# A change to a kernel

A Trainium2 kernel in raw Bass. Each change is traced through the code before it is run; then its result is given, and at the end why.

## The inputs

The reference program's inputs, by name, type and shape:

~~~text
x: float32 [4, 512, 256]
ctx_1024: float32 [4, 512, 256]
L0_xattn_Wq: float32 [256, 256]
L0_xattn_bq: float32 [256]
L0_xattn_Wk: float32 [256, 256]
L0_xattn_bk: float32 [256]
L0_xattn_Wv: float32 [256, 256]
L0_xattn_bv: float32 [256]
L0_xattn_Wo: float32 [256, 256]
L0_xattn_bo: float32 [256]
L0_ffn_w1: float32 [1024, 256]
L0_ffn_b1: float32 [1024]
L0_ffn_w2: float32 [256, 1024]
L0_ffn_b2: float32 [256]
~~~

## The kernel

This version passes the check below. Parts that the changes do not touch are left out, as marked.

~~~python
from contextlib import ExitStack
import numpy as np
import concourse.bass as bass
import concourse.mybir as mybir
F32 = mybir.dt.float32
BF16 = mybir.dt.bfloat16
I16 = mybir.dt.int16
I32 = mybir.dt.int32
ALU = mybir.AluOpType
ACT = mybir.ActivationFunctionType
AX = mybir.AxisListType
P = 128
NB, L, D = 4, 512, 256
H, DK = 16, 16
FF = 1024
NA = L // P
NC = D // P
NK = FF // P
TOPK = 6
NG = 2
GR = NB // NG * H
RE_E, IM_E, RE_O, IM_O = range(4)
NPART = 6
EPS = 1e-5
ABSENT = -3.0e38
SLOT = {0: 0, 3: 1, 2: 2, 1: 3}
# ... lines 27 to 32 left out
    def cos(f, n):
        return np.cos(theta * (np.multiply.outer(f, n) % L))
    def sin(f, n):
        return np.sin(theta * (np.multiply.outer(f, n) % L))
# ... lines 37 to 43 left out
    def im_even(n):
        rows = -c_even * sin(even, n)
        rows[0] = np.cos(np.pi * n) / L
        return rows
# ... lines 48 to 55 left out
def build(nc, x, ctx, wq_t, wkv_t, wo_t, bq, bkv, bo, w1_t, b1, w2_t, b2, c_forward, c_signal, c_eye, c_parts, out):
    es = ExitStack()
    with es:
        def sb(name, shape, dt=F32):
            return es.enter_context(nc.sbuf_tensor(name, shape, dt))
        def sem(name):
            return es.enter_context(nc.semaphore(name))
# ... lines 63 to 171 left out
        psum = es.enter_context(nc.psum_tensor("psum", [P, 8, L], F32))
        def bank(i):
            return psum[:, i, :]
        K_BANKS, Q_BANKS, A_BANKS = 0, 4, 6
        I_BANKS, O_BANKS, X_BANKS = 6, 2, 4
        M_BANKS = (A_BANKS, 0)
        G_BANKS = (3, 1)
        H_BANKS, Y_BANKS, T_BANKS = 0, 4, 6
        def tile(m, j, back):
            return m - (back - j + NA - 1) // NA, (j - back) % NA, m * NA + (j - back)
        ROUNDED, TURNED, COPIED, SUMMED, FINISHED = 2, 3, 4, 5, 6
        def needed(count):
            return not isinstance(count, int) or count > 0
        def t_bank(i):
            return bank(T_BANKS + i).bitcast(BF16)
        def x_bank(i):
            return bank(X_BANKS + i).bitcast(BF16)
        def rows(g):
            return slice(g * GR, (g + 1) * GR)
        s = {}
        for name in ("c_fwd_in", "wq_in", "wkv_in", "bias_in", "late_in", "b1_in", "b1_step", "b1_made", "s_full_made", "s_hi_made", "s_part_made", "s_mid_made", "aug_made", "w1_in", "w2_in", "x_in0", "x_in1", "x_in2", "x_in3", "c_in0", "c_in1", "c_in2", "c_in3",
                     "consts", "zeros_made", "stats_made", "mv_made", "rstd_t", "rstd_made", "xn_made", "x_sum_made", "xs_made",
                     "c_sum_made", "cs_made", "spec_done", "spec_copied", "q_done", "kv_done", "kv_copied",
                     "bkv_made", "kv_biased", "q_biased", "prod_made", "prod_used", "res_made",
                     "wabs_made", "wtot_made", "wmean_made", "wdeq_made", "wscale_made", "w_step", "w_quantised",
                     "cross_a", "cross_made", "corr_done", "corr_even_copied", "corr_made", "max_made", "neg_made", "sent_made",
                     "rest_made", "exp_made", "mask_made", "gsum_made", "grec_made", "g_made", "g_t_done", "g_t_copied",
                     "g_sum_made", "gs_made", "g_f_done", "g_f_copied", "g_ready",
                     "m_ab", "out_re_made", "m_cd", "out_im_made", "at_done", "pm_copied", "at_used",
                     "stats2_made", "mv2_made", "xc_made", "xmax_made", "xv_made", "xve_made", "xr_made", "xraw_made", "xm_made", "xinv_made", "xscale_made", "xround", "xq_made", "b2_added",
                     "xt_done", "xt_copied", "h_done", "hid_made", "hss_made", "hmax_made", "hms_made", "hr_made", "hr127_made", "hm_made", "hinv_made", "hdeq_made",
                     "hscale_made", "hround", "hq_made", "ht_done", "ht_copied", "y_done", "y_made",
                     "stored"):
            s[name] = sem(name)
        x_v = x.rearrange("b (a p) d -> p b a d", p=P)
        ctx_v = ctx.rearrange("b (a p) d -> p b a d", p=P)
        out_v = out.rearrange("b (a p) d -> p b a d", p=P)
        def by_heads(ap):
            return ap.rearrange("p f (h d) -> p f h d", d=DK)
        block = es.enter_context(nc.Block())
        @block.sync
        def _(sp):
            sp.dma_start(ctx_in[:, 0], ctx_v[:, 0]).then_inc(s["c_in0"], 16)
            sp.dma_start(forward[:], c_forward).then_inc(s["c_fwd_in"], 16)
            sp.dma_start(res[:, 0], x_v[:, 0]).then_inc(s["x_in0"], 16)
            sp.dma_start(wkv[:], wkv_t.rearrange("(c p) n -> p c n", p=P)).then_inc(s["wkv_in"], 16)
            sp.dma_start(wq[:], wq_t.rearrange("(c p) n -> p c n", p=P)).then_inc(s["wq_in"], 16)
            sp.dma_start(bq_row[:], bq.unsqueeze(0)).then_inc(s["bias_in"], 16)
            sp.dma_start(bkv_row[:], bkv.unsqueeze(0)).then_inc(s["bias_in"], 16)
            sp.dma_start(bo_all[:], bo.partition_broadcast(P)).then_inc(s["bias_in"], 16)
            sp.dma_start(b1_all[:], b1.partition_broadcast(NPART)).then_inc(s["b1_in"], 16)
            sp.dma_start(parts[:], c_parts).then_inc(s["b1_in"], 16)
            sp.dma_start(res[:, 1], x_v[:, 1]).then_inc(s["x_in1"], 16)
            sp.dma_start(ctx_in[:, 1], ctx_v[:, 1]).then_inc(s["c_in1"], 16)
            sp.dma_start(res[:, 2], x_v[:, 2]).then_inc(s["x_in2"], 16)
            sp.dma_start(w1f[:].rearrange("p (c n) -> p c n", c=NC), w1_t.rearrange("(c p) n -> p c n", p=P)).then_inc(s["w1_in"], 16)
            sp.dma_start(w2f[:].rearrange("p (c n) -> p c n", c=NK), w2_t.rearrange("(c p) n -> p c n", p=P)).then_inc(s["w2_in"], 16)
            sp.dma_start(res[:, 3], x_v[:, 3]).then_inc(s["x_in3"], 16)
            sp.dma_start(eye[:], c_eye).then_inc(s["late_in"], 16)
            sp.dma_start(to_signal[:], c_signal).then_inc(s["late_in"], 16)
            sp.dma_start(wo[:], wo_t.rearrange("(c p) n -> p c n", p=P)).then_inc(s["late_in"], 16)
            sp.dma_start(b2_all[:], b2.partition_broadcast(P)).then_inc(s["late_in"], 16)
            for n in (2, 3):
                sp.wait_ge(s["cs_made"], n - 1)
                sp.dma_start(ctx_in[:, n % 2], ctx_v[:, n]).then_inc(s[f"c_in{n}"], 16)
            with sp.Fori(0, NB) as m:
                for j in range(NA):
                    sp.wait_ge(s["y_made"], m * NA + (j + 1))
                    sp.dma_start(out_v[:, m, j], res[:, m, j]).then_inc(s["stored"], 16)
            sp.wait_ge(s["stored"], 16 * NA * NB)
        LATE = 4 * 16
        @block.tensor
        def _(pe):
            def spectrum(dst, even, odd, c, done):
                cols = slice(c * P, (c + 1) * P)
                parts = dst.rearrange("q (k f) -> q k f", k=4)
                pe.matmul(parts[:, 0:2, 0:64], even[:, 0, cols], forward[:, 0:128].rearrange("p (k f) -> p k f", k=2),
                          start=True, stop=False)
                pe.matmul(parts[:, 0:2, 64:128], even[:, 1, cols], forward[:, 128:256].rearrange("p (k f) -> p k f", k=2),
                          start=False, stop=False)
                pe.matmul(dst[:, 256:512], odd[:, 0, cols], forward[:, 256:512], start=False, stop=False)
                pe.matmul(dst[:, 256:512], odd[:, 1, cols], forward[:, 512:768], start=False, stop=True).then_inc(done, 1)
            def keep_busy(b, count):
                for _ in range(count):
                    pe.matmul(bank(b), zeros[:, 0:P], zeros[:], start=True, stop=True)
            pe.wait_ge(s["zeros_made"], 1)
            keep_busy(K_BANKS, 12)
            pe.wait_ge(s["c_fwd_in"], 16)
            def transform(n, before_kv=None, after_kv=None, after_q=None):
                for k in range(2):
                    even, odd, made = ((c_even, c_odd, s["cs_made"]), (x_even, x_odd, s["xs_made"]))[k]
                    pe.wait_ge(made, n + 1)
                    for c in range(NC):
                        if n or k:
                            pe.wait_ge(s["spec_copied"], n * 4 + (2 * k + c - 1))
                        if (n, k) == (3, 0):
                            pe.wait_ge(s["corr_made"], 1)
                        spectrum(bank(A_BANKS + c), even, odd, c, s["spec_done"])
                    if k == n == 0:
                        kv_spectra(0, 0)
                        kv_spectra(0, 1)
                if before_kv:
                    before_kv()
                if n:
                    kv_spectra(n, 0)
                if after_kv:
                    pe.wait_ge(s["spec_copied"], n * 4 + 4)
                    after_kv()
                q_spectra(n, 0)
                if after_q:
                    after_q()
                if n:
                    kv_spectra(n, 1)
                q_spectra(n, 1)
            def kv_spectra(n, fam):
                if fam == 0:
                    pe.wait_ge(s["wkv_in"], 16)
                    pe.wait_ge(s["spec_copied"], n * 4 + 2)
                for part in range(2):
                    ft = 2 * fam + part
                    if n:
                        pe.wait_ge(s["kv_copied"], n * 4 - 3 + ft)
                    for c in range(NC):
                        mm = pe.matmul(bank(K_BANKS + ft), c_f[:, c, ft * P:(ft + 1) * P], wkv[:, c, :],
                                       start=(c == 0), stop=(c == NC - 1))
                    mm.then_inc(s["kv_done"], 1)
            def q_spectra(n, fam):
                if fam == 0:
                    pe.wait_ge(s["wq_in"], 16)
                    pe.wait_ge(s["spec_copied"], n * 4 + 4)
                if n:
                    pe.wait_ge(s["prod_used"], n * 2 - 1 + fam)
                for part in range(2):
                    ft = 2 * fam + part
                    for c in range(NC):
                        mm = pe.matmul(psum[:, Q_BANKS + fam, part * D:(part + 1) * D], x_f[:, c, ft * P:(ft + 1) * P],
                                       wq[:, c, :], start=(c == 0), stop=(c == NC - 1))
                mm.then_inc(s["q_done"], 1)
            def correlate(g):
                pe.wait_ge(s["cross_made"], g * 4 + 4)
                pe.wait_ge(s["late_in"], LATE)
                if g:
                    pe.wait_ge(s["kv_copied"], 4 * NB)
                for fam in range(2):
                    for part in range(2):
                        ft = 2 * fam + part
                        mm = pe.matmul(psum[0:GR, M_BANKS[g] + 1 - fam, 0:2 * P], cross[:, ft, rows(g)], to_signal[:, ft, :],
                                       start=(part == 0), stop=(part == 1))
                    mm.then_inc(s["corr_done"], 1)
            def turn_g(g):
                pe.wait_ge(s["g_made"], g + 1)
                if g == 0:
                    pe.wait_ge(s["kv_copied"], 4 * (NB - 1))
                for a in range(NA):
                    mm = pe.transpose(psum[:, G_BANKS[g], a * GR:(a + 1) * GR], chosen[:, a * P:(a + 1) * P], eye[0:GR, 0:GR])
                mm.then_inc(s["g_t_done"], 1)
            def spectrum_g(g):
                pe.wait_ge(s["gs_made"], g * 2 + 2)
                gf = psum[:, M_BANKS[g], 0:4 * GR].rearrange("p (k n) -> p k n", k=4)
                r = rows(g)
                for part in range(2):
                    pe.matmul(gf[0:64, part, :], forward[:, part * 64:(part + 1) * 64], g_even[:, 0, r], start=True, stop=True)
                    pe.matmul(gf[64:128, part, :], forward[:, 128 + part * 64:128 + (part + 1) * 64], g_even[:, 1, r], start=True, stop=True)
                for part in range(2):
                    pe.matmul(gf[:, 2 + part, :], forward[:, 256 + part * P:256 + (part + 1) * P], g_odd[:, 0, r], start=True, stop=False)
                    mm = pe.matmul(gf[:, 2 + part, :], forward[:, 512 + part * P:512 + (part + 1) * P], g_odd[:, 1, r], start=False, stop=True)
                mm.then_inc(s["g_f_done"], 1)
            transform(0)
            transform(1)
            transform(2, after_q=lambda: correlate(0))
            transform(3, before_kv=lambda: turn_g(0), after_kv=lambda: spectrum_g(0))
            def inverse(n, c):
                if c == 0:
                    pe.wait_ge(s["out_re_made"], n + 1)
                    pe.wait_ge(s["out_im_made"], n + 1)
                if n:
                    pe.wait_ge(s["at_used"], n * 4 + (c - 3))
                else:
                    pe.wait_ge(s["g_f_copied"], 2)
                for ft in range(4):
                    fam, part = divmod(ft, 2)
                    mm = pe.matmul(psum[:, I_BANKS + c, fam * D:(fam + 1) * D], out_f[:, fam, part, c * P:(c + 1) * P],
                                   to_signal[:, ft, :], start=(ft == 0), stop=(ft == 3))
                mm.then_inc(s["at_done"], 1)
            def project(n, half):
                if half == 0:
                    pe.wait_ge(s["at_used"], n * 4 + 2)
                for k in range(2):
                    a = 2 * half + k
                    for c in range(NC):
                        mm = pe.matmul(psum[:, O_BANKS + half, k * D:(k + 1) * D], out_t[:, c, SLOT[a], :], wo[:, c, :],
                                       start=(c == 0), stop=(c == NC - 1))
                mm.then_inc(s["at_done"], 1)
            def turn_x(n):
                pe.wait_ge(s["aug_made"], n + 1)
                pe.wait_ge(s["xq_made"], n + 1)
                if n:
                    pe.wait_ge(s["xt_copied"], n * 2)
                t = x_bank(0).rearrange("p (a c r) -> p a c r", a=NA, c=NC)
                for a in range(NA):
                    for c in range(NC):
                        pe.transpose(t[:, a, c, :], xq[:, a, c * P:(c + 1) * P], eye16[:])
                for a in range(NA):
                    mm = pe.transpose(x_bank(1)[0:NPART, a * P:(a + 1) * P], aug[:, a, :], eye16[:])
                mm.then_inc(s["xt_done"], 1)
            inverse(0, 0)
            inverse(0, 1)
            correlate(1)
            project(0, 0)
            project(0, 1)
            inverse(1, 0)
            inverse(1, 1)
            turn_g(1)
            keep_busy(X_BANKS, 4)
            spectrum_g(1)
            project(1, 0)
            project(1, 1)
            pe.wait_ge(s["consts"], 3)
            for n in (2, 3):
                inverse(n, 0)
                inverse(n, 1)
                keep_busy(M_BANKS[1], 5)
                project(n, 0)
                project(n, 1)
                turn_x(n - 2)
            def up(m, j):
                _, _, t = tile(m, j, 0)
                if j == 0:
                    pe.wait_ge(s["xt_copied"], m * 2 + 2)
                if needed(t - 1):
                    pe.wait_ge(s["hid_made"], t - 1)
                for half in range(2):
                    cols = slice(half * L, (half + 1) * L)
                    dst = bank(H_BANKS + 2 * (j % 2) + half)
                    for c in range(NC):
                        pe.matmul(dst, xq_t[:, m, j, c, :], w1q[:, c, cols], start=(c == 0), stop=False)
                    mm = pe.matmul(dst, aug_t[:, m, j, :], b1_rows[:, cols], start=False, stop=True)
                mm.then_inc(s["h_done"], 1)
            def turn_h(m, j):
                m, j, t = tile(m, j, TURNED)
                pe.wait_ge(s["hq_made"], t + 1)
                if needed(t - 1):
                    pe.wait_ge(s["ht_copied"], t - 1)
                for k in range(NK):
                    mm = pe.transpose(t_bank(j % 2)[:, k * P:(k + 1) * P], hq[:, j % 2, k * P:(k + 1) * P], eye16[:])
                mm.then_inc(s["ht_done"], 1)
            def down(m, j):
                m, j, t = tile(m, j, SUMMED)
                pe.wait_ge(s["ht_copied"], t + 1)
                if needed(t - 1):
                    pe.wait_ge(s["y_made"], t - 1)
                for k in range(NK):
                    mm = pe.matmul(psum[:, Y_BANKS + j % 2, 0:D], hq_t[:, j % 2, k, :], w2q[:, k, :],
                                   start=(k == 0), stop=(k == NK - 1))
                mm.then_inc(s["y_done"], 1)
            pe.wait_ge(s["w_quantised"], 2)
            pe.wait_ge(s["b1_made"], 1)
            for m in (0, 1):
                for j in range(NA):
                    if (m, j) == (0, 1):
                        pe.wait_ge(s["at_used"], 4 * NB)
                    up(m, j)
                    if (m, j) == (0, 2):
                        keep_busy(T_BANKS + 1, 6)
                        turn_x(2)
                    if (m, j) == (1, 0):
                        turn_x(3)
                    if (m, j) == (1, 1):
                        pe.wait_ge(s["xt_copied"], 2 * NB)
                    if NA * m + j >= SUMMED:
                        down(m, j)
                    if NA * m + j >= TURNED:
                        turn_h(m, j)
            with pe.Fori(2, NB) as m:
                for j in range(NA):
                    up(m, j)
                    down(m, j)
                    turn_h(m, j)
            for j in range(SUMMED):
                down(NB, j)
                if j < TURNED:
                    turn_h(NB, j)
        @block.scalar
        def _(act):
            def copy_spectra(n, k):
                for c in range(NC):
                    act.wait_ge(s["spec_done"], n * 4 + (2 * k + c + 1))
                    act.copy((c_f, x_f)[k][:, c, :], bank(A_BANKS + c)).then_inc(s["spec_copied"], 1)
            def copy_kv(n, ft):
                act.wait_ge(s["kv_done"], n * 4 + (ft + 1))
                act.copy(kv_f[:, n, ft, :], bank(K_BANKS + ft)).then_inc(s["kv_copied"], 1)
            def exponents(g):
                act.wait_ge(s["neg_made"], g + 1)
                act.wait_ge(s["corr_made"], g + 1)
                act.activation(expd[:], corr[:, 0:L], ACT.Exp, bias=neg_top[:, 0:1], scale=1.0 / DK).then_inc(s["exp_made"], 1)
            def copy_corr_even(g):
                act.wait_ge(s["corr_done"], g * 2 + 1)
                act.copy(corr_even[:], psum[0:GR, M_BANKS[g] + 1, 0:2 * P]).then_inc(s["corr_even_copied"], 1)
            def copy_g(g):
                act.wait_ge(s["g_t_done"], g + 1)
                act.copy(g_t[:, :, rows(g)], psum[:, G_BANKS[g], 0:NA * GR].rearrange("p (a n) -> p a n", a=NA)).then_inc(s["g_t_copied"], 1)
            act.wait_ge(s["consts"], 1)
            act.activation(warm[:], half_neg[:, 0:1], ACT.Exp)
            for n in range(NB):
                copy_spectra(n, 0)
                if n:
                    copy_spectra(n, 1)
                if n == 3:
                    copy_g(0)
                for ft in range(4):
                    if (n, ft) == (2, 2):
                        copy_corr_even(0)
                    copy_kv(n, ft)
                if n == 0:
                    copy_spectra(n, 1)
                if n == 2:
                    exponents(0)
            def inverse_copy(n, c):
                act.wait_ge(s["at_done"], n * 4 + (c + 1))
                act.copy(pm[:, c], psum[:, I_BANKS + c, 0:2 * P]).then_inc(s["pm_copied"], 1)
            def centre(n):
                act.wait_ge(s["mv2_made"], n + 1)
                if n:
                    act.wait_ge(s["xround"], n)
                for a in range(NA):
                    ins = act.activation(xc[:, a, :], res[:, n, a, :], ACT.Identity, bias=mv[:, a, 0:1], scale=-1.0)
                ins.then_inc(s["xc_made"], 1)
            def copy_x(n):
                act.wait_ge(s["xt_done"], n + 1)
                act.copy(aug_t[:, n].rearrange("k a r -> k (a r)").bitcast(I32), x_bank(1)[0:NPART, 0:NA * P].bitcast(I32)).then_inc(s["xt_copied"], 1)
                act.copy(xq_t[:, n].rearrange("p a c r -> p (a c r)").bitcast(I32), x_bank(0).bitcast(I32)).then_inc(s["xt_copied"], 1)
            inverse_copy(0, 0)
            inverse_copy(0, 1)
            copy_corr_even(1)
            exponents(1)
            act.activation(warm[:], half_neg[:, 0:1], ACT.Gelu)
            inverse_copy(1, 0)
            inverse_copy(1, 1)
            copy_g(1)
            centre(0)
            inverse_copy(2, 0)
            inverse_copy(2, 1)
            centre(1)
            copy_x(0)
            inverse_copy(3, 0)
            inverse_copy(3, 1)
            centre(2)
            copy_x(1)
            def gelu(m, j):
                _, _, t = tile(m, j, 0)
                act.wait_ge(s["h_done"], t + 1)
                if needed(t - 3):
                    act.wait_ge(s["hq_made"], t - 3)
                hb = psum[:, H_BANKS + 2 * (j % 2):H_BANKS + 2 * (j % 2) + 2, :].rearrange("p k n -> p (k n)")
                act.activation(hid[j], hb, ACT.Gelu, scale=xdeq[:, m, j:j + 1]).then_inc(s["hid_made"], 1)
            def square(m, j):
                _, _, t = tile(m, j, 0)
                act.wait_ge(s["hid_made"], t + 1)
                act.activation(hsquare, hid[j], ACT.Square, scale=FF ** -0.5, accum_out=hss[:, j:j + 1]).then_inc(s["hss_made"], 1)
            def copy_h(m, j):
                m, j, t = tile(m, j, COPIED)
                act.wait_ge(s["ht_done"], t + 1)
                if needed(t - 1):
                    act.wait_ge(s["y_done"], t - 1)
                act.copy(hq_t[:, j % 2].rearrange("p k r -> p (k r)").bitcast(I32), t_bank(j % 2).bitcast(I32)).then_inc(s["ht_copied"], 1)
            for m in (0, 1):
                for j in range(NA):
                    gelu(m, j)
                    if NA * m + j >= COPIED:
                        copy_h(m, j)
                    if (m, j) == (1, 0):
                        copy_x(3)
                    if (m, j) == (0, 2):
                        centre(3)
                    square(m, j)
                    if (m, j) == (0, 2):
                        copy_x(2)
            with act.Fori(2, NB) as m:
                for j in range(NA):
                    gelu(m, j)
                    copy_h(m, j)
                    square(m, j)
            for j in range(COPIED):
                copy_h(NB, j)
        @block.vector
        def _(dve):
            def normalise(n, between=None):
                for a in range(NA):
                    ins = dve.bn_stats(stats[:, a, :], res[:, n, a, :])
                ins.then_inc(s["stats_made"], 1)
                dve.wait_ge(s["stats_made"], n + 1)
                for a in range(NA):
                    ins = dve.bn_aggr(mv[:, a, :], stats[:, a, :])
                ins.then_inc(s["mv_made"], 1)
                if between:
                    between()
                dve.wait_ge(s["rstd_made"], n + 1)
                for a in range(NA):
                    ins = dve.tensor_scalar(xn[:, a, :], res[:, n, a, :], mv[:, a, 0:1], rstd[:, a:a + 1], ALU.subtract, ALU.mult)
                ins.then_inc(s["xn_made"], 1)
            def combine_x(n):
                dve.wait_ge(s["xn_made"], n + 1)
                dve.tensor_tensor(x_sum[:], xn[:, 0:2, :], xn[:, 2:4, :], ALU.add).then_inc(s["x_sum_made"], 1)
                if n:
                    dve.wait_ge(s["spec_done"], n * 4)
                dve.tensor_tensor(x_odd[:], xn[:, 0:2, :], xn[:, 2:4, :], ALU.subtract)
                dve.wait_ge(s["x_sum_made"], n + 1)
                dve.tensor_tensor(x_even[:, 0, :], x_sum[:, 0, :], x_sum[:, 1, :], ALU.add)
                dve.tensor_tensor(x_even[:, 1, :], x_sum[:, 0, :], x_sum[:, 1, :], ALU.subtract).then_inc(s["xs_made"], 1)
            def multiply(n):
                for fam in range(2):
                    q = psum[:, Q_BANKS + fam, :].rearrange("p (k d) -> p k d", k=2)
                    k_re, k_im = kv_f[:, n, 2 * fam, 0:D], kv_f[:, n, 2 * fam + 1, 0:D]
                    dve.wait_ge(s["q_done"], n * 2 + (fam + 1))
                    if fam == 0:
                        dve.scalar_tensor_tensor(q[0:1, 0, :], bq_row[:], float(L), q[0:1, 0, :], ALU.mult, ALU.add).then_inc(s["q_biased"], 1)
                        dve.wait_ge(s["kv_biased"], n + 1)
                        dve.wait_ge(s["q_biased"], n + 1)
                    dve.wait_ge(s["kv_copied"], n * 4 + (2 * fam + 2))
                    dve.tensor_tensor(prod[:, 0:2, :], q, kv_f[:, n, 2 * fam:2 * fam + 2, 0:D], ALU.mult)
                    dve.tensor_tensor(prod[:, 2, :], q[:, 1, :], k_re, ALU.mult)
                    dve.tensor_tensor(prod[:, 3, :], q[:, 0, :], k_im, ALU.mult).then_inc(s["prod_made"], 1)
                    dve.wait_ge(s["prod_made"], n * 2 + (fam + 1))
                    dve.tensor_reduce(prod_sum[:, fam, :, bass.ds(n * H, H)], prod[:].rearrange("p k (h d) -> p k h d", d=DK),
                                      AX.X, ALU.add).then_inc(s["prod_used"], 1)
                    dve.wait_ge(s["prod_used"], n * 2 + (fam + 1))
            dve.memset(zeros[:], 0.0).then_inc(s["zeros_made"], 1)
            dve.memset(half_neg[:], -0.5)
            dve.memset(eps[:], EPS)
            dve.memset(eps1[:], 1.0 + EPS)
            dve.memset(eps2[:], EPS * EPS)
            dve.memset(c127[:], 127.0)
            dve.memset(ones[:], 1.0)
            dve.memset(one_neg[:], -1.0).then_inc(s["consts"], 1)
            dve.memset(corr[:, L:L + 2], ABSENT).then_inc(s["consts"], 1)
            def sum_weights():
                for k, (w, arrived) in enumerate(((w1f, s["w1_in"]), (w2f, s["w2_in"]))):
                    dve.wait_ge(arrived, 16)
                    dve.tensor_reduce(wsum[:, k:k + 1], w[:], AX.X, ALU.add, apply_absolute_value=True).then_inc(s["wabs_made"], 1)
            def quantise_weights():
                dve.wait_ge(s["wtot_made"], 1)
                dve.tensor_scalar(wmean[:], wtot[:], 1.0 / (D * FF), 1e-5, ALU.mult, ALU.max).then_inc(s["wmean_made"], 1)
                dve.wait_ge(s["wmean_made"], 1)
                dve.tensor_scalar(wdeq[:], wmean[:], 1.0 / 127.0, None, ALU.mult).then_inc(s["wdeq_made"], 1)
                dve.wait_ge(s["wdeq_made"], 1)
                dve.reciprocal(winv[:], wdeq[:, 0:1])
                dve.reciprocal(wscale[:], wmean[:]).then_inc(s["wscale_made"], 1)
                dve.wait_ge(s["wscale_made"], 1)
                for k, (w, wq_) in enumerate(((w1f, w1q), (w2f, w2q))):
                    dve.tensor_scalar(wround, w[:], wscale[:, k:k + 1], 1.0, ALU.mult, ALU.min).then_inc(s["w_step"], 1)
                    dve.wait_ge(s["w_step"], k + 1)
                    dve.tensor_scalar(wq_[:].rearrange("p c n -> p (c n)"), wround, -1.0, None, ALU.max).then_inc(s["w_quantised"], 1)
                    dve.wait_ge(s["w_quantised"], k + 1)
            def part_b1():
                dve.wait_ge(s["b1_in"], 32)
                dve.tensor_copy(b1_part[:], b1_all[:]).then_inc(s["b1_step"], 1)
                dve.wait_ge(s["b1_step"], 1)
                dve.scalar_tensor_tensor(b1_all[:], b1_part[:], parts[:, 0:1], b1_all[:], ALU.mult, ALU.add).then_inc(s["b1_step"], 1)
            def part_b1_again():
                dve.wait_ge(s["b1_step"], 2)
                dve.tensor_copy(b1_part[:], b1_all[:]).then_inc(s["b1_step"], 1)
                dve.wait_ge(s["b1_step"], 3)
                dve.scalar_tensor_tensor(b1_rows[:], b1_part[:], parts[:, 1:2], b1_all[:], ALU.mult, ALU.add).then_inc(s["b1_made"], 1)
            def cross_spectra(g):
                r = rows(g)
                e_re, e_im = cross[:, RE_E:RE_O + 1:2, r], cross[:, IM_E:IM_O + 1:2, r]
                dve.tensor_tensor(e_re, prod_sum[:, :, 0, r], prod_sum[:, :, 1, r], ALU.add).then_inc(s["cross_made"], 1)
                dve.tensor_tensor(e_im, prod_sum[:, :, 2, r], prod_sum[:, :, 3, r], ALU.subtract).then_inc(s["cross_made"], 1)
                dve.wait_ge(s["cross_made"], g * 4 + 2)
                dve.tensor_copy(cross[0:1, RE_E, r], prod_sum[0:1, 0, 0, r]).then_inc(s["cross_made"], 1)
                dve.tensor_copy(cross[0:1, IM_E, r], prod_sum[0:1, 0, 1, r]).then_inc(s["cross_made"], 1)
            def choose(g):
                dve.wait_ge(s["corr_even_copied"], g + 1)
                dve.wait_ge(s["corr_done"], g * 2 + 2)
                even = corr_even[:].rearrange("n (a t) -> n a t", a=2)
                odd = psum[0:GR, M_BANKS[g], 0:2 * P].rearrange("n (a t) -> n a t", a=2)
                delays = corr[:, 0:L].rearrange("n (a t) -> n a t", a=NA)
                dve.tensor_tensor(delays[:, 0:4:3], even, odd, ALU.add)
# ... lines 650 to 660 left out
            def weigh(g):
                dve.wait_ge(s["mask_made"], g + 1)
                dve.wait_ge(s["exp_made"], g + 1)
                dve.tensor_tensor_reduce(out=expd[:], in0=expd[:], in1=rest[:, 0:L], scale=1.0, scalar=0.0,
                                         op0=ALU.mult, op1=ALU.add, accum_out=gsum[:]).then_inc(s["gsum_made"], 1)
                dve.wait_ge(s["gsum_made"], g + 1)
                dve.reciprocal(grec[:], gsum[:]).then_inc(s["grec_made"], 1)
                dve.wait_ge(s["grec_made"], g + 1)
                dve.tensor_scalar(chosen[:], expd[:], grec[:, 0:1], None, ALU.mult).then_inc(s["g_made"], 1)
            def combine_g(g):
                r = rows(g)
                dve.wait_ge(s["g_t_copied"], g + 1)
                dve.tensor_tensor(g_sum[:, :, r], g_t[:, 0:2, r], g_t[:, 2:4, r], ALU.add).then_inc(s["g_sum_made"], 1)
                dve.tensor_tensor(g_odd[:, :, r], g_t[:, 0:2, r], g_t[:, 2:4, r], ALU.subtract).then_inc(s["gs_made"], 1)
                dve.wait_ge(s["g_sum_made"], g + 1)
                dve.tensor_tensor(g_even[:, 0, r], g_sum[:, 0, r], g_sum[:, 1, r], ALU.add)
                dve.tensor_tensor(g_even[:, 1, r], g_sum[:, 0, r], g_sum[:, 1, r], ALU.subtract).then_inc(s["gs_made"], 1)
            def copy_g_spectrum(g):
                r = rows(g)
                dve.wait_ge(s["g_f_done"], g + 1)
                gf = psum[:, M_BANKS[g], 0:4 * GR].rearrange("p (f k n) -> p f k n", f=2, k=2)
                dve.tensor_copy(g_re[:, :, r], gf[:, :, 0, :]).then_inc(s["g_f_copied"], 1)
                dve.tensor_copy(g_im[:, :, r], gf[:, :, 1, :]).then_inc(s["g_f_copied"], 1)
                dve.wait_ge(s["g_f_copied"], g * 2 + 2)
                dve.tensor_copy(g_rx[:, :, r], g_re[:, :, r]).then_inc(s["g_ready"], 1)
                dve.wait_ge(s["g_ready"], g * 3 + 1)
                dve.tensor_copy(g_rx[0:1, 0, r], g_im[0:1, 0, r]).then_inc(s["g_ready"], 1)
                dve.wait_ge(s["g_ready"], g * 3 + 2)
                dve.memset(g_im[0:1, 0, r], 0.0).then_inc(s["g_ready"], 1)
            def g_of(g, n):
                return g[:, :, bass.ds(n * H, H)].unsqueeze(3).broadcast_to([P, 2, H, DK])
            def v_of(n, part):
                return by_heads(kv_f[:, n, part:part + 3:2, D:2 * D])
            def out_re_products(n):
                if n % (NB // NG) == 0:
                    dve.wait_ge(s["g_ready"], n // (NB // NG) * 3 + 3)
                if n:
                    dve.wait_ge(s["out_re_made"], n)
                dve.tensor_tensor(by_heads(m_a[:]), v_of(n, 0), g_of(g_re, n), ALU.mult)
                dve.tensor_tensor(by_heads(m_b[:]), v_of(n, 1), g_of(g_im, n), ALU.mult).then_inc(s["m_ab"], 1)
            def out_re(n):
                dve.wait_ge(s["m_ab"], n + 1)
                if n:
                    dve.wait_ge(s["at_done"], n * 4 - 2)
                dve.tensor_tensor(out_f[:, :, 0, :], m_a[:], m_b[:], ALU.subtract).then_inc(s["out_re_made"], 1)
            def inverse_out(n, c):
                dve.wait_ge(s["pm_copied"], n * 2 + (c + 1))
                odd = psum[:, I_BANKS + c, 2 * P:4 * P]
                dve.tensor_tensor(out_t[:, c, 0:2].rearrange("p a t -> p (a t)"), pm[:, c], odd, ALU.add)
                dve.tensor_tensor(out_t[:, c, 2:4].rearrange("p a t -> p (a t)"), pm[:, c], odd, ALU.subtract).then_inc(s["at_used"], 1)
            def add_residual(n, half):
                dve.wait_ge(s["at_done"], n * 4 + (3 + half))
                if half == 0:
                    dve.wait_ge(s["res_made"], n + 1)
                x1 = res[:, n, 2 * half:2 * half + 2, :].rearrange("p a d -> p (a d)")
                dve.tensor_tensor(x1, x1, bank(O_BANKS + half), ALU.add).then_inc(s["at_used"], 1)
            def stats2(n):
                dve.wait_ge(s["at_used"], n * 4 + 4)
                for a in range(NA):
                    ins = dve.bn_stats(stats[:, a, :], res[:, n, a, :])
                ins.then_inc(s["stats2_made"], 1)
            def mean_var2(n):
                dve.wait_ge(s["stats2_made"], n + 1)
                if n:
                    dve.wait_ge(s["xv_made"], n)
                for a in range(NA):
                    ins = dve.bn_aggr(mv[:, a, :], stats[:, a, :])
                ins.then_inc(s["mv2_made"], 1)
            def row_max(n):
                dve.wait_ge(s["xc_made"], n + 1)
                dve.tensor_reduce(xmax[:], xc[:], AX.X, ALU.max, apply_absolute_value=True).then_inc(s["xmax_made"], 1)
            def x_raw(n):
                dve.wait_ge(s["xmax_made"], n + 1)
                dve.wait_ge(s["xr_made"], n + 1)
                dve.tensor_tensor(xraw[:], xmax[:], xr[:], ALU.mult).then_inc(s["xraw_made"], 1)
            def x_clip(n):
                dve.wait_ge(s["xraw_made"], n + 1)
                dve.tensor_scalar(xm[:], xraw[:], 1e-5, None, ALU.max).then_inc(s["xm_made"], 1)
            def x_inverse(n):
                dve.wait_ge(s["xm_made"], n + 1)
                if n:
                    dve.wait_ge(s["s_full_made"], n)
                dve.reciprocal(xinv[:], xm[:]).then_inc(s["xinv_made"], 1)
                dve.tensor_scalar(xdeq[:, n], xm[:], wdeq[:, 0:1], None, ALU.mult)
            def x_scale(n):
                dve.wait_ge(s["xinv_made"], n + 1)
                dve.scalar_tensor_tensor(xscale[:], xinv[:], -127.0, xr[:], ALU.mult, ALU.mult).then_inc(s["xscale_made"], 1)
            def quantise_x(n):
                dve.wait_ge(s["xscale_made"], n + 1)
                if n:
                    dve.wait_ge(s["xq_made"], n)
                for a in range(NA):
                    ins = dve.tensor_scalar(xround[:, a, :], xc[:, a, :], xscale[:, a:a + 1], None, ALU.mult)
                ins.then_inc(s["xround"], 1)
                dve.wait_ge(s["xround"], n + 1)
                if n:
                    dve.wait_ge(s["xt_done"], n)
                dve.tensor_copy(xq[:].rearrange("p a d -> p (a d)"), xround[:].rearrange("p a d -> p (a d)")).then_inc(s["xq_made"], 1)
# ... lines 759 to 834 left out
            def hidden_max(m, j):
                _, _, t = tile(m, j, 0)
                dve.wait_ge(s["hid_made"], t + 1)
                dve.tensor_reduce(hmax[:, j:j + 1], hid[j], AX.X, ALU.max, apply_absolute_value=True).then_inc(s["hmax_made"], 1)
            def quantise_h(m, j):
                m, j, t = tile(m, j, ROUNDED)
                dve.wait_ge(s["hscale_made"], t + 1)
                dve.tensor_scalar(hround[:, j % 2, :], hid[j], hscale[:, j:j + 1], None, ALU.mult).then_inc(s["hround"], 1)
            def whole_h(m, j):
                m, j, t = tile(m, j, ROUNDED)
                dve.wait_ge(s["hround"], t + 1)
                if needed(t - 1):
                    dve.wait_ge(s["ht_done"], t - 1)
                dve.tensor_copy(hq[:, j % 2, :], hround[:, j % 2, :]).then_inc(s["hq_made"], 1)
            def finish(m, j):
                m, j, t = tile(m, j, FINISHED)
                dve.wait_ge(s["y_done"], t + 1)
                dve.wait_ge(s["hdeq_made"], t + 1)
                dve.wait_ge(s["b2_added"], t + 1)
                dve.scalar_tensor_tensor(res[:, m, j, :], psum[:, Y_BANKS + j % 2, 0:D], hdeq[:, j:j + 1],
                                         res[:, m, j, :], ALU.mult, ALU.add).then_inc(s["y_made"], 1)
# ... lines 856 to 890 left out
            def layer_rstd(n):
                pool.wait_ge(s["mv_made"], n + 1)
                pool.tensor_scalar(var_all[:], mv[:, :, 1], 1.0, EPS, ALU.mult, ALU.add).then_inc(s["rstd_t"], 1)
                pool.wait_ge(s["rstd_t"], n + 1)
                pool.tensor_tensor(rstd[:], var_all[:], half_neg[:], ALU.pow).then_inc(s["rstd_made"], 1)
            def combine(n):
                p = n % 2
                pool.wait_ge(s[f"c_in{n}"], 16)
                pool.wait_ge(s["cs_made"], n)
                pool.tensor_tensor(c_sum[:], ctx_in[:, p, 0:2, :], ctx_in[:, p, 2:4, :], ALU.add).then_inc(s["c_sum_made"], 1)
                if n:
                    pool.wait_ge(s["spec_done"], n * 4 - 2)
                pool.tensor_tensor(c_odd[:], ctx_in[:, p, 0:2, :], ctx_in[:, p, 2:4, :], ALU.subtract)
                pool.wait_ge(s["c_sum_made"], n + 1)
                pool.tensor_tensor(c_even[:, 0, :], c_sum[:, 0, :], c_sum[:, 1, :], ALU.add)
                pool.tensor_tensor(c_even[:, 1, :], c_sum[:, 0, :], c_sum[:, 1, :], ALU.subtract).then_inc(s["cs_made"], 1)
            def bias_kv(n):
                pool.wait_ge(s["kv_copied"], n * 4 + 1)
                row = kv_f[0:1, n, RE_E, :]
                pool.tensor_tensor(row, row, bkv_dc[:], ALU.add).then_inc(s["kv_biased"], 1)
            def bias_res(n):
                pool.wait_ge(s["xn_made"], n + 1)
                pool.tensor_tensor(res[:, n], res[:, n], bo_all[:].unsqueeze(1).broadcast_to([P, NA, D]), ALU.add).then_inc(s["res_made"], 1)
# ... lines 914 to 929 left out
            def g_of(g, n):
                return g[:, :, bass.ds(n * H, H)].unsqueeze(3).broadcast_to([P, 2, H, DK])
            def v_of(n, part):
                return by_heads(kv_f[:, n, part:part + 3:2, D:2 * D])
            def out_im_products(n):
                if n % (NB // NG) == 0:
                    pool.wait_ge(s["g_ready"], n // (NB // NG) * 3 + 3)
                if n:
                    pool.wait_ge(s["out_im_made"], n)
                pool.tensor_tensor(by_heads(m_c[:]), v_of(n, 1), g_of(g_rx, n), ALU.mult)
                pool.tensor_tensor(by_heads(m_d[:]), v_of(n, 0), g_of(g_im, n), ALU.mult).then_inc(s["m_cd"], 1)
            def out_im(n):
                pool.wait_ge(s["m_cd"], n + 1)
                if n:
                    pool.wait_ge(s["at_done"], n * 4 - 2)
                pool.tensor_tensor(out_f[:, :, 1, :], m_c[:], m_d[:], ALU.add).then_inc(s["out_im_made"], 1)
# ... lines 946 to 963 left out
            def h_deq(m, j):
                m, j, t = tile(m, j, TURNED)
                if needed(t - 3):
                    pool.wait_ge(s["y_made"], t - 3)
                p = slice(j, j + 1)
                pool.tensor_tensor(hdeq[:, p], hm[:, p], wdeq[:, 1:2], ALU.mult).then_inc(s["hdeq_made"], 1)
            def x_rms(n):
                pool.wait_ge(s["mv2_made"], n + 1)
                pool.tensor_tensor(xv[:], mv[:, :, 1], eps1[:], ALU.mult).then_inc(s["xv_made"], 1)
                pool.wait_ge(s["xv_made"], n + 1)
                pool.tensor_tensor(xve[:], xv[:], eps2[:], ALU.add).then_inc(s["xve_made"], 1)
                pool.wait_ge(s["xve_made"], n + 1)
                if n:
                    pool.wait_ge(s["xscale_made"], n)
                pool.tensor_tensor(xr[:], xve[:], half_neg[:], ALU.pow).then_inc(s["xr_made"], 1)
# ... lines 979 to 991 left out
            def add_b2(m, j):
                m, j, _ = tile(m, j, TURNED)
                if j == 0:
                    pool.wait_ge(s["xc_made"], m + 1)
                pool.tensor_tensor(res[:, m, j, :], res[:, m, j, :], b2_all[:], ALU.add).then_inc(s["b2_added"], 1)
# ... lines 997 to 1028 left out
def kernel(**inputs):
    import concourse.bacc as bacc
    from concourse.bass_utils import run_bass_kernel_spmd
    def given(name):
        return np.ascontiguousarray(inputs[name])
    def turned(name):
        return np.ascontiguousarray(np.asarray(inputs[name]).T)
# ... lines 1036 to 1055 left out
    args = [nc.dram_tensor(f"in_{k}", a.shape, mybir.dt.from_np(a.dtype), kind="ExternalInput").ap() for k, a in arrays.items()]
    out = nc.dram_tensor("out", (NB, L, D), F32, kind="ExternalOutput").ap()
# ... lines 1058 to 1061 left out
~~~

## The check

Each version is built for the chip and then run in the instruction-level simulator with its race detector on. The run must end, and the outputs must be finite and agree with the reference within bounds. A version can fail by a data race, a semaphore race, a deadlock, NaN or inf, wrong values, a read of memory that it has not written, or a refusal by the build. The simulator fills memory that was never written with NaN and refuses most reads of bytes that still belong to an earlier tile.

## Change 1, to the kernel above

~~~diff
--- before.py
+++ after.py
@@ -390,7 +390,7 @@
             for n in (2, 3):
                 inverse(n, 0)
                 inverse(n, 1)
-                keep_busy(M_BANKS[1], 5)
+                keep_busy(X_BANKS + 1, 5)
                 project(n, 0)
                 project(n, 1)
                 turn_x(n - 2)
@@ -432,9 +432,11 @@
                         pe.wait_ge(s["at_used"], 4 * NB)
                     up(m, j)
                     if (m, j) == (0, 2):
-                        keep_busy(T_BANKS + 1, 6)
+                        keep_busy(T_BANKS + 1, 9)
                         turn_x(2)
                     if (m, j) == (1, 0):
+                        pe.wait_ge(s["xt_copied"], 6)
+                        keep_busy(X_BANKS, 10)
                         turn_x(3)
                     if (m, j) == (1, 1):
                         pe.wait_ge(s["xt_copied"], 2 * NB)
~~~

### Trace

1. The diff, hunk by hunk.
 - Hunk 1: in the tail loop `for n in (2, 3)`, the dummy matmuls move from `M_BANKS[1]` (bank 0) to `X_BANKS + 1` (bank 5), still 5 of them, each writing all 512 columns.
 - Hunk 2a: at (0, 2), `keep_busy(T_BANKS + 1, ...)` goes from 6 to 9 matmuls in bank 7.
 - Hunk 2b: at (1, 0), a wait `xt_copied >= 6` and 10 dummy matmuls into bank 4 are added before `turn_x(3)`.

2. Operand legality. `keep_busy` writes `bank(b)` from `zeros`, 512 fp32 columns, exactly one 2 KiB bank. Banks 5, 7 and 4 exist. `zeros` is memset before `zeros_made`, which PE waited on at its start. This is legal.

3. Users of bank 5. Q family 1 is `psum[:, Q_BANKS + fam]` with fam 1, read by DVE in `multiply`. `x_bank(1)` is bank 5, written by `turn_x` through `x_bank(1)[0:NPART, ...]` and read by ACT in `copy_x`. Later `Y_BANKS + j % 2` reaches it for odd j.

4. Hunk 1, first trip, n=2. Can the dummy writes meet `multiply(3)` reading bank 5? PE has already run `correlate(1)`, which waits `cross_made >= 8`. Those increments come from `cross_spectra(1)`, which reads `prod_sum` for rows 32..63 (batches 2 and 3). `multiply(3)` ends by waiting `prod_used >= 8`, after its last bank-5 read. The first trip is therefore ordered. `turn_x(0)` follows on PE and overwrites the zeros it needs to overwrite; matmuls complete in program order.

5. Hunk 1, last trip, n=3. PE order is `turn_x(0)`, `inverse(3, 0)`, `inverse(3, 1)`, `keep_busy(5, 5)`, `project(3, 0)`, `project(3, 1)`, `turn_x(1)`. `turn_x(0)` has put the transposed `aug` of batch 0 into bank 5 and raised `xt_done` to 1. The reader is ACT's `copy_x(0)`: `act.wait_ge(s["xt_done"], n + 1)`, then a copy of `x_bank(1)[0:NPART, ...]` raising `xt_copied` to 1. Does PE learn that this copy ended before the dummy writes?

6. The waits in between. `inverse(3, 0)` waits `out_re_made >= 4`, `out_im_made >= 4` and `at_used >= 9`; `inverse(3, 1)` waits `at_used >= 10`. Counts 9 and 10 come from `inverse_out(2, 0)` and `inverse_out(2, 1)`, which wait `pm_copied` 5 and 6. ACT raises those in `inverse_copy(2, 0)` and `inverse_copy(2, 1)`, both ahead of `centre(1)` and `copy_x(0)`. `out_re(3)` and `out_im(3)` wait `at_done >= 10`, raised by `inverse(2, 1)` on PE. None of these implies `copy_x(0)`.

7. Could an indirect chain through DVE or Pool imply it? After `copy_x(0)` starts, ACT next raises `xt_copied` 1 and 2, then `pm_copied` 7 and 8. The latter two need `at_done` 13 and 14 from `inverse(3, *)` itself; `project(3, 0)` waits `at_used >= 14`, which would cover the copy, but it stands after `keep_busy`. The printed `quantise_x(1)` waits `xt_done`, not `xt_copied`. `xc_made` 2 is from `centre(1)`, before the copy, and `xc_made` 3 is after `inverse_copy(3, 1)`. `aug_parts` and the DVE call order are partly left out; no printed line gives an edge from `xt_copied` to PE here.

8. The guard that exists is `pe.wait_ge(s["xt_copied"], n * 2)` in `turn_x(1)`, value 2, issued after these five writes. The old target, bank 0, was not the bank `copy_x` reads. Now PE writes bank 5, partitions 0..127, against ACT reading partitions 0..5 of bank 5. The Trainium skill's PSUM page says such a PE write beside a ScalarE access in one bank and quadrant is a collision, with no arbitration. If the writes land first, `aug_t[:, 0]` becomes zeros and the bias rows of batch 0 vanish; unordered access is found either way.

9. Hunk 2a. Bank 7 at (0, 2): PE has waited `at_used >= 16` at (0, 1), after every inverse use of bank 7. `turn_h` first reaches t_bank(1) later on PE. Three more matmuls change only time.

10. Hunk 2b. `copy_x(2)` raises `xt_copied` to 5 and then 6 after reading bank 4. ACT reaches it following gelu (0, 2), before it needs (1, 0), and `turn_x(3)` waits for 6 anyway, so no new cycle arises. `down` first runs at count 5, (1, 1), so bank 4 holds no live sum. This hunk is ordered.

11. Weighing. Hunks 2a and 2b hold. The n=3 trip of hunk 1 writes bank 5 with no order against `copy_x(0)`; possible wrong values would be a consequence of that same race. The forecast is a data race on PSUM bank 5.

Verdict before the run: it fails with a data race (chance of passing: 6 in 100).

### Result

The version failed with a data race.

~~~text
PsumBankConflict: PSUM bank conflict (core 0): Activation READ(psum) and the earlier PE WRITE(psum) both use PSUM bank 5, partitions 0-31, and nothing orders them: the earlier instruction is PE instruction #251 and engine Activation is only synchronized with PE instructions through #241.
Prior Instruction I-487 :  PE Matmult out=[dt.float32@psum_set+2560:[[4096, 128], [1, 512]]] in=[dt.bfloat16@zeros_set:[[512, 128], [1, 512]], dt.bfloat16@zeros_set:[[512, 128], [1, 128]]] start_tensor_calc=True stop_tensor_calc=True tile_size=(128, 128) tile_position=(0, 0) 
Current Instruction I-1098 : ACT TensorCopy wait:S[xt_done]>=1 out=[dt.int32@aug_t_set:[[1024, 6], [1, 256]]] in=[dt.int32@psum_set+2560:[[4096, 6], [1, 256]]]  update:S[xt_copied]++1
~~~

## Trying a fix

Steps 5 to 8 found this. I-1098 is `copy_x(0)`, whose wait `xt_done>=1` covers PE only through #241; #251 (I-487) is a dummy matmul of the n=3 trip in bank 5. Waiting for `xt_copied` 2 before that trip's dummies supplies the missing order.

~~~diff
--- before.py
+++ after.py
@@ -391,4 +391,6 @@
                 inverse(n, 0)
                 inverse(n, 1)
+                if n == 3:
+                    pe.wait_ge(s["xt_copied"], 2)
                 keep_busy(X_BANKS + 1, 5)
                 project(n, 0)
~~~

PE now writes bank 5 only after both copies of `copy_x(0)`. No cycle is added: the dummies raise no semaphore, and `project(3, 0)` already waits for `at_used` 14, which follows `copy_x(0)` on ACT. Increments 3 and 4 need the later `turn_x(1)`, so they follow the wait. The dummies in banks 7 and 4 look ordered by `at_used` 16 and `xt_copied` 6. The left-out DVE lines are the small remaining risk. Chance of passing: 94 in 100.

The patched version passed the check.

The run passed and confirms that the added wait orders the dummies after `copy_x(0)`; the patched version was not run on a chip. The patch cures the fault and keeps the move to bank 5. The second copy reads bank 4, so count 1 would already cover bank 5. Waiting for count 2 rules out overlap of the n=3 dummies with that second copy, which the fault does not require; the missing order against the first copy is the fault itself. The hunks for banks 7 and 4 passed together with it.

## Why change 1 failed

The deciding rule is the checker's, and the Trainium skill's PSUM page states it too: a TensorE write and a ScalarE read in one bank and quadrant need an order. Before the change these dummies wrote bank 0, whose last reader, `copy_g_spectrum(1)`, is ordered through `g_ready >= 6` and then `out_re_made >= 3` in `inverse(2, 0)`. A chip would be harmed too: if the two meet, the page gives a collision error and wrong read data, and if the dummies finish first, the copy reads their zeros, since they write the very words that it reads (not run).

The trace in hindsight. The forecast was right. Steps 5 to 8 decided it and hold: `at_used` 9 and 10 do not imply the copy, while 14 would but comes after the dummies. Step 4 rests partly on the DVE call order, which is left out, and step 7 says so for its own search. The result settles step 7's doubt: no hidden edge orders this pair. The failing run does not test the later `keep_busy` calls of steps 9 and 10; the patched version keeps them and passes.

To carry over. When a dummy matmul is moved to another PSUM bank, find that bank's latest access by another engine, read or write, for every loop trip, and check that the PE wait covering that access comes before the dummy, not merely before the next real write.
